# A change to a kernel

A Trainium2 kernel in raw Bass. Each change is traced through the code before it is run; then its result is given, and at the end why.

## The inputs

The reference program's inputs, by name, type and shape:

~~~text
x: float32 [16, 256, 128, 128]
L0_conv_w1: float32 [256, 256]
L0_conv_b1: float32 [256]
L0_conv_w2: float32 [256, 256]
L0_conv_b2: float32 [256]
L1_conv_attn_w1: float32 [64, 256]
L1_conv_attn_w2: float32 [256, 64]
L1_conv_refine_w: float32 [256, 1, 3, 3]
L1_conv_refine_b: float32 [256]
~~~

## The kernel

This version passes the check below. Parts that the changes do not touch are left out, as marked.

~~~python
from contextlib import ExitStack
import concourse.bass as bass
from concourse import mybir
ALU = mybir.AluOpType
ACT = mybir.ActivationFunctionType
F32 = mybir.dt.float32
AX_X = mybir.AxisListType.X
P = 128
# ... lines 9 to 16 stand in the diff
    HID = a1t.shape[1]
    GROUP = C // 32
    ROWS = 8
    CP = ROWS * W
    K = H // ROWS
    BANK = 512
# ... lines 23 to 30 stand in the diff
    x1v = x1_dram.rearrange("b (o p) n -> p (b o) n", p=P)
    with ExitStack() as ctx:
        def sb(name, shape):
            return ctx.enter_context(nc.sbuf_tensor(name, shape, F32))
        def sem(name):
            return ctx.enter_context(nc.semaphore(name))
        body = sb("body", [P, HALVES, H + 2, PITCH])
# ... lines 38 to 43 stand in the diff
        w1_s = sb("w1_s", [P, HALVES, C])
        w2_s = sb("w2_s", [P, HALVES, C])
        att1 = sb("att1", [P, HALVES, HID])
        att2 = sb("att2", [HID, C])
        taps = sb("taps", [P, HALVES, 9])
        vecs = sb("vecs", [P, 3, HALVES])
# ... lines 50 to 60 stand in the diff
        u_total = sb("u_total", [P, 4])
        h_stats = sb("h_stats", [P, HALVES, 2 * K, 6])
        h_mv = sb("h_mv", [P, HALVES, 2])
# ... lines 64 to 68 left out
        neg_pivot = sb("neg_pivot", [P, 4])
# ... lines 70 to 76 left out
        grstd = sb("grstd", [P, 4])
# ... lines 78 to 82 left out
        attn = sb("attn", [P, HALVES])
        alpha = sb("alpha", [P, HALVES])
        padk = sb("padk", [P, HALVES])
        u_neg_pivot = sb("u_neg_pivot", [P, HALVES])
# ... lines 87 to 94 left out
        ps_conv = ctx.enter_context(nc.psum_tensor("ps_conv", [P, HALVES, CP], F32))
        ps_dw = ctx.enter_context(nc.psum_tensor("ps_dw", [P, HALVES, CP], F32))
# ... lines 97 to 99 left out
        ps_at = ps_conv[:, 1, BANK:BANK + 2]
        ps_b2 = ps_dw[:, 1, 0:2]
        const_loaded = sem("const_loaded")
        const_pool = sem("const_pool")
        const_dve = sem("const_dve")
        x_loaded = [sem(f"x_loaded{q}") for q in range(2)]
        stat_loaded = [sem(f"stat_loaded{q}") for q in range(2)]
        fin_loaded = [sem(f"fin_loaded{n}") for n in range(4)]
        out_stored = [sem(f"out_stored{n}") for n in range(4)]
        spilled = [sem(f"spilled{q}") for q in range(2)]
        conv1_done = sem("conv1_done")
        h_written = sem("h_written")
        conv2_done = sem("conv2_done")
# ... lines 113 to 118 stand in the diff
        x_pivot = sem("x_pivot")
        x_summed = sem("x_summed")
        relu_done = sem("relu_done")
        leaky_done = sem("leaky_done")
        out_ready = sem("out_ready")
        h_counted = sem("h_counted")
        h_chain = sem("h_chain")
# ... lines 126 to 131 stand in the diff
        H_STEPS = ["top", "aggr0", "aggr1", "ve", "rstd", "w0", "w1", "prod", "neg", "beta"]
# ... lines 133 to 148 stand in the diff
            return ap.rearrange("p (r w) -> p r w", w=W)
        block = ctx.enter_context(nc.Block())
        @block.sync
        def _(sp):
            for dst, src in ((w1_raw[:], w1t.rearrange("(o p) n -> p o n", p=P)),
# ... lines 154 to 158 left out
                sp.dma_start(dst, src).then_inc(const_loaded, 16)
# ... lines 160 to 167 left out
            def reload_fin(b, k, j, q):
                for o in range(HALVES):
                    sp.wait_ge(out_stored[2 * q + o], 16 * (b * (K // 2) + j))
                load_fin(b, k, q)
            def conv1_streams(b, final):
                with sp.Fori(1, K // 2) as j:
                    for q in range(2):
                        k = 2 * j + q
                        sp.wait_ge(conv1_done, b * 2 * K + 2 * (k - 1))
# ... lines 177 to 179 left out
                for q in range(2):
                    sp.wait_ge(conv1_done, b * 2 * K + 2 * (K - 1 + q))
                    load_x(b, q, q)
            def spill_x1(b, k, q):
                sp.wait_ge(x1_half, b * 2 * K + 2 * (k + 1))
                for o in range(HALVES):
                    sp.dma_start(x1v[:, bass.ds(b * HALVES + o, 1), bass.ds(k * CP, CP)]
                                 .rearrange("p a (r w) -> p (a r) w", w=W),
                                 rows(o, k * ROWS + 1, ROWS)).then_inc(spilled[q], 16)
            def conv2_streams(b, last):
# ... lines 190 to 193 left out
                        load_x(b, k + 2, q)
                for q in range(2):
                    spill_x1(b, K - 2 + q, q)
# ... lines 197 to 206 stand in the diff
            conv1_streams(0, False)
            conv2_streams(0, False)
            with sp.Fori(1, B - 1) as b:
                conv1_streams(b, True)
                conv2_streams(b, False)
            conv1_streams(B - 1, True)
# ... lines 213 to 217 left out
        def _(pool):
# ... lines 219 to 235 left out
            def group_rsqrts(n, with_x):
                pool.wait_ge(g_chain, after(G_STEPS, n, "ve"))
                power(grstd[:], tmp4[:], 4).then_inc(g_chain, 1)
                if with_x:
                    pool.wait_ge(x_chain, after(X_STEPS, n, "te"))
                    power(xr[:], xs_[:], 2).then_inc(x_chain, 1)
            def u_rsqrt(b):
                pool.wait_ge(u_chain, after(U_STEPS, b, "te"))
                power(uv[:, 4, :], uv[:, 3, :], 2).then_inc(u_chain, 1)
# ... lines 245 to 258 stand in the diff
                pe.wait_ge(x_loaded[q], 16 * (b * K + j + 1))
                for o in range(HALVES):
                    if not (isinstance(b, int) and isinstance(j, int) and b == 0 and j == 0 and q == 0):
                        pe.wait_ge(h_written, b * 2 * K + 4 * j + 2 * q + o - 1)
                    for n in range(2):
                        for i in range(HALVES):
                            mm = pe.matmul(ps_conv[:, o, n * BANK:(n + 1) * BANK],
# ... lines 266 to 268 left out
                    mm.then_inc(conv1_done, 1)
            def conv1_phase(b):
                pe.wait_ge(x_chain, after(X_STEPS, b, "bias"))
                if not isinstance(b, int):
                    pe.wait_ge(a_chain, after(A_STEPS, b - 1, "sigmoid"))
# ... lines 274 to 278 left out
            def conv2_weights(b):
                pe.wait_ge(h_chain, after(H_STEPS, b, "w1"))
                for o in range(HALVES):
                    for i in range(HALVES):
# ... lines 283 to 296 stand in the diff
                mm.then_inc(conv2_done, 1)
            def dw_half(b, k, o, edge=None):
# ... lines 299 to 310 stand in the diff
                    dw_half(b, k, o, edge)
            def group_product(n, dst, src, before):
                pe.wait_ge(g_chain, after(G_STEPS, n, before))
                pe.matmul(dst, group[:], src, start=True, stop=True).then_inc(g_chain, 1)
            def x_bias(n):
                pe.wait_ge(x_chain, after(X_STEPS, n, "w1"))
                for o in range(HALVES):
                    for i in range(HALVES):
                        mm = pe.matmul(ps_b1[:, o:o + 1], w1_s[:, i, o * P:(o + 1) * P],
                                       mean[:, i:i + 1], start=i == 0, stop=i == HALVES - 1)
                mm.then_inc(x_chain, 1)
            def attention_hidden(b):
                pe.wait_ge(a_chain, after(A_STEPS, b, "pool"))
                for i in range(HALVES):
                    mm = pe.matmul(ps_hid, att1[:, i, :], pooled[:, i:i + 1],
                                   start=i == 0, stop=i == HALVES - 1)
                mm.then_inc(a_chain, 1)
            def attention_out(b):
                pe.wait_ge(a_chain, after(A_STEPS, b, "leaky"))
                for o in range(HALVES):
                    mm = pe.matmul(ps_at[:, o:o + 1], att2[:, o * P:(o + 1) * P], hidden[:],
                                   start=True, stop=True)
# ... lines 333 to 358 stand in the diff
            group_product(0, ps_gm, mean[:], "mean")
            group_product(0, ps_gq, tmp4[:], "q")
            x_bias(0)
            conv1_phase(0)
            with pe.Fori(0, B - 1) as b:
                conv2_phase(b, False)
# ... lines 365 to 367 left out
        def _(act):
            def load_stat(b, k, q, wait=None):
                if wait is not None:
                    act.wait_ge(x_summed, wait)
                act.dma_start(stat_ring[:, q], xv[:, bass.ds(b * HALVES, HALVES), bass.ds(k * CP, CP)]
                              ).then_inc(stat_loaded[q], 16)
            def store_out(b, k, q, o):
# ... lines 375 to 482 stand in the diff
                                     ).then_inc(relu_done, 1)
            def write_h(b, k, o):
                act.wait_ge(conv1_done, b * 2 * K + 2 * k + o + 1)
                nc.scalar.activation(rows(o, k * ROWS + 1, ROWS), grid(ps_conv[:, o]), ACT.Relu,
                                     bias=bias1[:, o:o + 1]).then_inc(h_written, 1)
            def final_phase(b, conv1):
# ... lines 489 to 502 left out
                act.wait_ge(u_chain, after(U_STEPS, b, "rshift"))
# ... lines 504 to 511 left out
                for o in range(HALVES):
                    store_out(b, K - 1, 1, o)
# ... lines 514 to 526 stand in the diff
            with act.Fori(0, B - 1) as b:
                conv2_phase(b, False)
                final_phase(b, True)
            conv2_phase(B - 1, True)
            final_phase(B - 1, False)
            for n in range(4):
                act.wait_ge(out_stored[n], 16 * B * (K // 2))
        @block.vector
        def _(dve):
            V = nc.vector
            def step(chain, steps, n, name, make):
                at = steps.index(name)
                if not (at == 0):
                    dve.wait_ge(chain, n * len(steps) + at)
                make().then_inc(chain, 1)
# ... lines 542 to 561 left out
            def x_steps_to_weights(n):
                s = lambda name, make: step(x_chain, X_STEPS, n, name, make)
                dve.wait_ge(g_chain, after(G_STEPS, n, "rstd"))
# ... lines 565 to 567 left out
                dve.wait_ge(x_chain, after(X_STEPS, n, "rstd"))
                V.tensor_tensor(xs_[:], xr[:], grstd[:, 0:2], ALU.mult).then_inc(x_chain, 1)
# ... lines 570 to 574 left out
                s("bias", lambda: V.tensor_tensor(bias1[:], b1c, ps_b1, ALU.subtract))
# ... lines 576 to 579 left out
            def h_steps(b):
# ... lines 581 to 583 left out
                for i in range(HALVES):
                    V.bn_aggr(h_mv[:, i, :], h_stats[:, i].rearrange("p a b -> p (a b)")
                              ).then_inc(h_chain, 1)
                s("ve", lambda: V.tensor_scalar(h_ve[:], h_mv[:, :, 1], EPS, None, ALU.add))
                for i in range(HALVES):
                    s(f"w{i}", lambda i=i: V.tensor_scalar(w2_s[:, i, :], w2_raw[:, i, :],
                                                           h_rstd[:, i:i + 1], None, ALU.mult))
                s("neg", lambda: V.tensor_tensor(neg_beta2[:], ps_b2, b2c, ALU.subtract))
                s("beta", lambda: V.tensor_scalar(beta2[:], neg_beta2[:], -1.0, None, ALU.mult))
                dve.wait_ge(h_chain, after(H_STEPS, b, "beta"))
                V.tensor_copy(add_back[:, 2:4], beta2[:])
            def write_x1(b, j, q):
# ... lines 596 to 629 stand in the diff
                s("kcols", lambda: V.tensor_tensor(k_cols[:], edge_cols[:], wide, ALU.mult))
                corners = taps[:].rearrange("p o (y x) -> p o y x", x=3)[:, :, 0:3:2, 0:3:2]
# ... lines 632 to 645 stand in the diff
                n = H - ROWS
                lr = body[:, :, 0:n, 1:W + 1:W - 1]
                s("cols", lambda: V.tensor_tensor(lr, lr, k_cols[:].unsqueeze(2).to_broadcast([P, HALVES, n, 2]), ALU.add))
                c = body[:, :, 0, 1:W + 1:W - 1]
                s("corner", lambda: V.tensor_tensor(c, c, k_corner[:, :, 0, :], ALU.subtract))
            def last_edge_steps(b, o):
                s = lambda name, make: step(u_chain, U_STEPS, b, name, make)
                r = body[:, o, H - 1, 1:W + 1]
                dve.wait_ge(u_written, b * 2 * K + 2 * (K - 1) + o + 1)
                s(f"bottom{o}", lambda: V.tensor_scalar(r, r, k_rows[:, o, 1:2], None, ALU.add))
                lr = body[:, o, H - ROWS:H, 1:W + 1:W - 1]
                s(f"cols{o}", lambda: V.tensor_tensor(lr, lr, k_cols[:, o:o + 1, :].to_broadcast([P, ROWS, 2]), ALU.add))
                c = body[:, o, H - 1, 1:W + 1:W - 1]
                s(f"corner{o}", lambda: V.tensor_tensor(c, c, k_corner[:, o, 1, :], ALU.subtract))
            def u_steps(b):
# ... lines 661 to 666 stand in the diff
                s("var", lambda: V.scalar_tensor_tensor(out=v(1), in0=u_total[:, 2:4], scalar=1.0 / NPIX,
                                                        in1=v(1), op0=ALU.mult, op1=ALU.subtract))
                s("vt", lambda: V.scalar_tensor_tensor(out=v(3), in0=v(1), scalar=0.0, in1=alpha[:],
                                                       op0=ALU.max, op1=ALU.mult))
                s("vt2", lambda: V.tensor_tensor(v(3), v(3), alpha[:], ALU.mult))
# ... lines 672 to 676 left out
                dve.wait_ge(m_chain, after(M_STEPS, b, "d"))
# ... lines 678 to 685 left out
                s("last", lambda: V.tensor_tensor(out_shift[:], v(2), beta2[:], ALU.add))
            def conv2_phase(b, last):
                write_x1(b, 0, 0)
                write_x1(b, 0, 1)
                write_x1(b, 1, 0)
                write_u(b, 0, 0, 0, 0)
                write_u(b, 0, 0, 0, 1)
                write_x1(b, 1, 1)
                write_u(b, 1, 0, 1, 0)
                write_u(b, 1, 0, 1, 1)
                with dve.Fori(2, K // 2) as j:
                    for q in range(2):
                        write_x1(b, j, q)
# ... lines 699 to 724 stand in the diff
            def make_out(b, j, q):
                at = b * 2 * K + 4 * j + 2 * q
                for o in range(HALVES):
                    dve.wait_ge(relu_done, at + o + 1)
                    V.scalar_tensor_tensor(out=grid(ps_dw[:, o]), in0=rows(o, (2 * j + q) * ROWS, ROWS),
                                           scalar=slope_scale[:, o:o + 1], in1=grid(ps_dw[:, o]),
                                           op0=ALU.mult, op1=ALU.add).then_inc(leaky_done, 1)
                for o in range(HALVES):
                    dve.wait_ge(fin_loaded[2 * q + o], 16 * (b * (K // 2) + j + 1))
                    dve.wait_ge(leaky_done, at + o + 1)
                    V.scalar_tensor_tensor(out=fin_ring[:, q, o], in0=ps_dw[:, o],
                                           scalar=out_shift[:, o:o + 1], in1=fin_ring[:, q, o],
                                           op0=ALU.add, op1=ALU.add).then_inc(out_ready, 1)
            def count_h(b, j, q):
                for o in range(HALVES):
                    dve.wait_ge(h_written, b * 2 * K + 4 * j + 2 * q + o + 1)
                    for n in range(2):
                        k2 = 4 * j + 2 * q + n
                        ins = V.bn_stats(h_stats[:, o, bass.ds(k2, 1), :].rearrange("p a b -> p (a b)"),
                                         rows(o, 2 * (2 * j + q) * BROWS + 1 + n * BROWS, BROWS))
                    ins.then_inc(h_counted, 1)
            V.memset(part[:], 0.0).then_inc(const_dve, 1)
            V.memset(neg_pivot[:, 2:4], 0.0).then_inc(const_dve, 1)
            V.memset(add_back[:], 0.0).then_inc(const_dve, 1)
            V.memset(body[:], 0.0).then_inc(const_dve, 1)
# ... lines 750 to 756 stand in the diff
                         AX_X).then_inc(const_dve, 1)
# ... lines 758 to 765 stand in the diff
            x_steps_to_weights(0)
            x_steps_to_bias(0)
            u_pivot_step(0)
            with dve.Fori(0, K // 2) as j:
# ... lines 770 to 811 left out
~~~

## The check

Each version is built for the chip and then run in the instruction-level simulator with its race detector on. The run must end, and the outputs must be finite and agree with the reference within bounds. A version can fail by a data race, a semaphore race, a deadlock, NaN or inf, wrong values, a read of memory that it has not written, or a refusal by the build. The simulator fills memory that was never written with NaN and refuses most reads of bytes that still belong to an earlier tile.

## Change 1, to the kernel above

~~~diff
--- before.py
+++ after.py
@@ -9,8 +9,13 @@
 EPS = 1e-5
 SLOPE = 0.01
 TAPS = [(dy, dx) for dy in (-1, 0, 1) for dx in (-1, 0, 1)]
-PE_TAPS = [[4, 1, 7], [4, 1, 7]]
-DVE_TAPS = [[t for t in range(9) if t not in PE_TAPS[o]] for o in range(2)]
+SUMMED_TAPS = [[0, 2, 6], [0, 2, 6]]
+PE_TAPS = [[4, 1], [4, 1, 7]]
+PE_TAIL = [[4, 1, 7, 3], [4, 1, 7, 3]]
+def rest(pe_taps):
+    return [[t for t in range(9) if t not in pe_taps[o] + SUMMED_TAPS[o]] for o in range(2)]
+DVE_TAPS, DVE_TAIL = rest(PE_TAPS), rest(PE_TAIL)
+TAIL = 2
 def conv_preact_kernel(nc, x, w1t, b1, w2t, b2, a1t, a2t, rw, rb, out):
     B, C, H, W = x.shape
     HALVES = C // P
@@ -23,8 +28,8 @@
     BROWS = BANK // W
     NPIX = H * W
     PITCH = W + 2
-    NT = [len(DVE_TAPS[o]) for o in range(HALVES)]
-    assert HALVES == 2 and CP == 2 * BANK and K % 2 == 0
+    NSUM = len(SUMMED_TAPS[0])
+    assert H == W and HALVES == 2 and CP == 2 * BANK and K % 2 == 0
     xv = x.rearrange("b (o p) h w -> p (b o) (h w)", p=P)
     ov = out.rearrange("b (o p) h w -> p (b o) (h w)", p=P)
     x1_dram = nc.dram_tensor("x1_dram", [B, C, NPIX], F32, kind="Internal").ap()
@@ -38,6 +43,8 @@
         x_ring = sb("x_ring", [P, 2, HALVES, CP])
         stat_ring = sb("stat_ring", [P, 2, HALVES, CP])
         fin_ring = sb("fin_ring", [P, 2, HALVES, CP])
+        tap_part = [fin_ring[:, o, 0] for o in range(HALVES)]
+        tap_product = [fin_ring[:, o, 1] for o in range(HALVES)]
         unused = ctx.enter_context(nc.sbuf_tensor("unused", [P, 4, CP], mybir.dt.bfloat16))
         w1_raw = sb("w1_raw", [P, HALVES, C])
         w2_raw = sb("w2_raw", [P, HALVES, C])
@@ -50,11 +57,13 @@
         b1c, b2c, rbc = (vecs[:, i, :] for i in range(3))
         ident = sb("ident", [P, P])
         group = sb("group", [P, P])
-        diag = sb("diag", [P, HALVES, max(map(len, PE_TAPS)), P])
+        diag = sb("diag", [P, HALVES, len(PE_TAIL[0]), P])
         minus_half = sb("minus_half", [P, 4])
         tap_sum = sb("tap_sum", [P, HALVES])
         edge_rows = sb("edge_rows", [P, HALVES, 2])
         edge_cols = sb("edge_cols", [P, HALVES, 2])
+        edge_weight = sb("edge_weight", [P, HALVES])
+        corner_sum = sb("corner_sum", [P, HALVES])
         part = sb("part", [P, 8, K])
         total = sb("total", [P, 8])
         u_part = sb("u_part", [P, 4, K + 2])
@@ -113,6 +122,8 @@
         x1_half = sem("x1_half")
         x1_squared = sem("x1_squared")
         dw_products = sem("dw_products")
+        tap_multiplied = sem("tap_multiplied")
+        tap_summed = sem("tap_summed")
         tap_added = sem("tap_added")
         u_written = sem("u_written")
         u_summed = sem("u_summed")
@@ -126,6 +137,7 @@
         g_chain = sem("g_chain")
         x_chain = sem("x_chain")
         a_chain = sem("a_chain")
+        k_chain = sem("k_chain")
         u_chain = sem("u_chain")
         edge_summed = sem("edge_summed")
         m_chain = sem("m_chain")
@@ -133,16 +145,27 @@
         G_STEPS = ["total", "dm", "dm2", "var", "var0", "mean", "prod", "gmean", "dev", "dev2",
                    "q", "prod2", "ve", "rstd"]
         X_STEPS = ["t", "t2", "te", "rstd", "s", "w0", "w1", "prod", "bias", "pivots", "upivot"]
-        A_STEPS = ["pool", "hid", "copy", "leaky", "att", "sigmoid", "alpha", "k", "krows", "kcols",
-                   "kcorner", "kw", "akw", "c0"]
+        K_STEPS = ["k", "krows", "kcols", "kcorner", "ksum", "kpivot", "kw"]
+        A_STEPS = ["pool", "hid", "copy", "leaky", "att", "sigmoid", "alpha", "akw", "c0"]
         U_STEPS = ["top", "cols", "corner", "bottom0", "cols0", "corner0", "bottom1", "cols1",
                    "corner1", "total", "m", "m2", "var", "vt", "vt2", "te", "rstd", "rscale", "rshift",
                    "sscale", "oshift", "last"]
         M_STEPS = ["mean", "am", "mu", "d"]
         CONST_CLEARED = 4
-        CONST_DVE = CONST_CLEARED + sum(map(len, PE_TAPS)) + 3
+        CONST_DVE = CONST_CLEARED + sum(map(len, PE_TAIL)) + 6
         def after(steps, n, name):
             return n * len(steps) + steps.index(name) + 1
+        def taps_before(b, k, o):
+            each = [len(DVE_TAPS[i]) for i in range(HALVES)]
+            tail = [len(DVE_TAIL[i]) for i in range(HALVES)]
+            whole = (K - TAIL) * sum(each)
+            if isinstance(k, int) and k >= K - TAIL:
+                return b * (whole + TAIL * sum(tail)) + whole + (k - K + TAIL) * sum(tail) + o * tail[0]
+            return b * (whole + TAIL * sum(tail)) + k * sum(each) + o * each[0]
+        def products_before(b, k, o):
+            return (b * K + k) * 2 * NSUM + o * NSUM
+        def sums_before(b, k, o):
+            return (b * K + k) * 2 * (NSUM - 1) + o * (NSUM - 1)
         def rows(o, first, count, c0=1, cn=W):
             return body[:, o, bass.ds(first, count), c0:c0 + cn]
         def grid(ap):
@@ -197,10 +220,8 @@
                     if not last:
                         load_x(b + 1, q, q)
                 for q in range(2):
+                    sp.wait_ge(tap_added, taps_before(b, K - 1, q) + 1)
                     sp.wait_ge(spilled[q], 32 * (b + 1) * (K // 2))
-                    for o in range(HALVES):
-                        if not (isinstance(b, int) and b == 0):
-                            sp.wait_ge(out_stored[2 * q + o], 16 * b * (K // 2))
                     load_fin(b, q, q)
             for q in range(2):
                 load_x(0, q, q)
@@ -245,14 +266,27 @@
             def h_rsqrt(b):
                 pool.wait_ge(h_chain, after(H_STEPS, b, "ve"))
                 power(h_rstd[:], h_ve[:], 2).then_inc(h_chain, 1)
+            def sum_taps(b, k, o):
+                for m in range(1, NSUM):
+                    pool.wait_ge(tap_multiplied, products_before(b, k, o) + m + 1)
+                    if m > 1:
+                        pool.wait_ge(tap_summed, sums_before(b, k, o) + m - 1)
+                    nc.gpsimd.tensor_tensor(tap_part[o], tap_part[o], tap_product[o], ALU.add
+                                            ).then_inc(tap_summed, 1)
+            def conv2_phase(b, with_x):
+                with pool.Fori(0, K - 1) as k:
+                    for o in range(HALVES):
+                        sum_taps(b, k, o)
+                sum_taps(b, K - 1, 0)
+                group_rsqrts(b + 1, with_x)
+                sum_taps(b, K - 1, 1)
+                u_rsqrt(b)
             group_rsqrts(0, True)
             h_rsqrt(0)
             with pool.Fori(0, B - 1) as b:
-                group_rsqrts(b + 1, True)
-                u_rsqrt(b)
+                conv2_phase(b, True)
                 h_rsqrt(b + 1)
-            group_rsqrts(B, False)
-            u_rsqrt(B - 1)
+            conv2_phase(B - 1, False)
         @block.tensor
         def _(pe):
             def conv1_chunk(b, j, q):
@@ -283,14 +317,18 @@
                         mm = pe.matmul(ps_b2[:, o:o + 1], w2_s[:, i, o * P:(o + 1) * P],
                                        h_mv[:, i, 0:1], start=i == 0, stop=i == HALVES - 1)
                 mm.then_inc(h_chain, 1)
-            def conv2_chunk(b, j, q, first=False):
-                k = 2 * j + q
-                if not first:
-                    pe.wait_ge(x1_half, b * 2 * K + 2 * k)
-                for o in range(HALVES):
+            def conv2_chunk(b, k):
+                ps = ps_dw if isinstance(k, int) and k == 1 else ps_conv
+                for o in range(HALVES):
+                    if isinstance(k, int) and k == 1:
+                        pe.wait_ge(h_chain, after(H_STEPS, b, "neg"))
+                    elif isinstance(k, int) and k == 2:
+                        pe.wait_ge(x1_half, b * 2 * K + o + 1)
+                    elif not (isinstance(k, int) and k == 0):
+                        pe.wait_ge(x1_half, b * 2 * K + 2 * k + o - 1)
                     for n in range(2):
                         for i in range(HALVES):
-                            mm = pe.matmul(ps_conv[:, o, n * BANK:(n + 1) * BANK],
+                            mm = pe.matmul(ps[:, o, n * BANK:(n + 1) * BANK],
                                            w2_s[:, i, o * P:(o + 1) * P],
                                            rows(i, k * ROWS + 1 + n * BROWS, BROWS),
                                            start=i == 0, stop=i == HALVES - 1)
@@ -299,12 +337,13 @@
                 pe.wait_ge(x1_half, b * 2 * K + 2 * (k + (1 if edge == "last" else 2)))
                 if edge != "first":
                     pe.wait_ge(u_written, b * 2 * K + 2 * k + o - 1)
+                mine = PE_TAIL[o] if isinstance(k, int) and k >= K - TAIL else PE_TAPS[o]
                 for n in range(2):
-                    for m, t in enumerate(PE_TAPS[o]):
+                    for m, t in enumerate(mine):
                         dy, dx = TAPS[t]
                         mm = pe.matmul(ps_dw[:, o, n * BANK:(n + 1) * BANK], diag[:, o, m],
                                        rows(o, k * ROWS + 1 + dy + n * BROWS, BROWS, 1 + dx),
-                                       start=m == 0, stop=m == len(PE_TAPS[o]) - 1)
+                                       start=m == 0, stop=m == len(mine) - 1)
                 mm.then_inc(dw_products, 1)
             def dw_chunk(b, k, edge=None):
                 for o in range(HALVES):
@@ -333,26 +372,24 @@
                 mm.then_inc(a_chain, 1)
             def conv2_phase(b, last):
                 conv2_weights(b)
-                conv2_chunk(b, 0, 0, first=True)
-                conv2_chunk(b, 0, 1)
-                conv2_chunk(b, 1, 0)
+                for k in range(3):
+                    conv2_chunk(b, k)
                 dw_chunk(b, 0, "first")
-                conv2_chunk(b, 1, 1)
+                conv2_chunk(b, 3)
                 dw_chunk(b, 1)
-                with pe.Fori(2, K // 2) as j:
-                    for q in range(2):
-                        conv2_chunk(b, j, q)
-                        dw_chunk(b, 2 * j + q - 2)
+                with pe.Fori(4, K) as k:
+                    conv2_chunk(b, k)
+                    dw_chunk(b, k - 2)
                 dw_half(b, K - 2, 0)
                 group_product(b + 1, ps_gm, mean[:], "mean")
+                dw_half(b, K - 2, 1)
                 group_product(b + 1, ps_gq, tmp4[:], "q")
-                dw_half(b, K - 2, 1)
+                dw_half(b, K - 1, 0, "last")
                 if not last:
                     x_bias(b + 1)
                 attention_hidden(b)
-                dw_half(b, K - 1, 0, "last")
+                dw_half(b, K - 1, 1, "last")
                 attention_out(b)
-                dw_half(b, K - 1, 1, "last")
             pe.wait_ge(const_pool, 6)
             pe.wait_ge(const_loaded, 16 * 8)
             pe.wait_ge(const_dve, CONST_DVE)
@@ -375,108 +412,135 @@
                 act.wait_ge(out_ready, b * 2 * K + 2 * k + o + 1)
                 act.dma_start(ov[:, bass.ds(b * HALVES + o, 1), bass.ds(k * CP, CP)],
                               fin_ring[:, q, o:o + 1]).then_inc(out_stored[2 * q + o], 16)
-            def x_sums(b, j, q, freed=None):
-                act.wait_ge(stat_loaded[q], 16 * (b * (K // 2) + j + 1))
-                k = 2 * j + q
-                if freed is None:
-                    nc.scalar.mul(neg_pivot[:, 0:2], stat_ring[:, 0, :, 0], -1.0).then_inc(x_pivot, 1)
-                    act.wait_ge(x_pivot, b + 1)
-                for o in range(HALVES):
-                    src = stat_ring[:, q, o, :]
-                    if freed is not None:
-                        freed(o)
-                    nc.scalar.activation(unused[:, 2 + o], src, ACT.Identity,
-                                         accum_out=part[:, o, bass.ds(k, 1)])
-                    nc.scalar.activation(src, src, ACT.Square,
-                                         bias=neg_pivot[:, o:o + 1],
-                                         accum_out=part[:, 4 + o, bass.ds(k, 1)]).then_inc(x_summed, 1)
             def after_x(b, k, o):
-                act.wait_ge(x_summed, b * 2 * K + 2 * k + o + 1)
+                act.wait_ge(x_summed, b * 4 * K + 4 * k + HALVES + o + 1)
             def after_u(b, k, o):
                 act.wait_ge(u_summed, b * 2 * K + 2 * k + o + 1)
             def after_x1(b, k, o):
                 act.wait_ge(x1_squared, b * 2 * K + 2 * k + o + 1)
-            def x1_squares(b, k, freed):
-                for o in range(HALVES):
-                    act.wait_ge(x1_half, b * 2 * K + 2 * k + o + 1)
+            def x_pivots(b):
+                act.wait_ge(stat_loaded[0], 16 * (b * (K // 2) + 1))
+                nc.scalar.mul(neg_pivot[:, 0:2], stat_ring[:, 0, :, 0], -1.0).then_inc(x_pivot, 1)
+                act.wait_ge(x_pivot, b + 1)
+            def x_sums(b, j, q):
+                act.wait_ge(stat_loaded[q], 16 * (b * (K // 2) + j + 1))
+                for o in range(HALVES):
+                    src = stat_ring[:, q, o, :]
+                    nc.scalar.activation(src, src, ACT.Identity,
+                                         accum_out=part[:, o, bass.ds(2 * j + q, 1)]
+                                         ).then_inc(x_summed, 1)
+            def x_squares(b, j, q, freed=None):
+                k = 2 * j + q
+                for o in range(HALVES):
+                    act.wait_ge(x_summed, b * 4 * K + 4 * k + o + 1)
                     if freed is not None:
                         freed(o)
+                    nc.scalar.activation(unused[:, 2 + o], stat_ring[:, q, o, :], ACT.Square,
+                                         bias=neg_pivot[:, o:o + 1],
+                                         accum_out=part[:, 4 + o, bass.ds(k, 1)]).then_inc(x_summed, 1)
+            def x1_squares(b, k):
+                for o in range(HALVES):
+                    act.wait_ge(x1_half, b * 2 * K + 2 * k + o + 1)
+                    if not (isinstance(k, int) and k == 0):
+                        after_x1(b, k - 1, o)
                     nc.scalar.activation(grid(unused[:, o]), rows(o, k * ROWS + 1, ROWS), ACT.Square,
                                          bias=neg_pivot[:, 2 + o:3 + o],
                                          accum_out=part[:, 6 + o, bass.ds(k, 1)]).then_inc(x1_squared, 1)
-            def u_sums(b, k, freed, skip_top=0):
+            def u_squares(b, k, freed, skip_top=0):
                 n = ROWS - skip_top
                 for o in range(HALVES):
                     act.wait_ge(u_written, b * 2 * K + 2 * k + o + 1)
                     freed(o)
-                    src = rows(o, k * ROWS + skip_top, n, 2, W - 2)
-                    for m, func in enumerate((ACT.Identity, ACT.Square)):
-                        dst = unused[:, 2 * (1 - o) + m]
-                        made = nc.scalar.activation(grid(dst)[:, 0:n, 0:W - 2], src, func,
-                                                    bias=u_neg_pivot[:, o:o + 1],
-                                                    accum_out=u_part[:, 2 * m + o, bass.ds(k, 1)])
-                    made.then_inc(u_summed, 1)
+                    nc.scalar.activation(grid(unused[:, 2 + o])[:, 0:n, 0:W - 2],
+                                         rows(o, k * ROWS + skip_top, n, 2, W - 2), ACT.Square,
+                                         bias=u_neg_pivot[:, o:o + 1],
+                                         accum_out=u_part[:, 2 + o, bass.ds(k, 1)]
+                                         ).then_inc(u_summed, 1)
+            def multiply_taps(b, k, o, numbers):
+                for m in numbers:
+                    dy, dx = TAPS[SUMMED_TAPS[o][m]]
+                    if m == 0:
+                        if not (isinstance(k, int) and k == K - 1):
+                            act.wait_ge(x1_half, b * 2 * K + 2 * (k + 1) + o + 1)
+                        if not (isinstance(k, int) and k == 0):
+                            act.wait_ge(tap_added, taps_before(b, k - 1, o) + 1)
+                        else:
+                            for n in range(2):
+                                act.wait_ge(out_stored[2 * o + n], 16 * b * (K // 2))
+                    if m > 1:
+                        act.wait_ge(tap_summed, sums_before(b, k, o) + m - 1)
+                    nc.scalar.activation(grid(tap_part[o] if m == 0 else tap_product[o]),
+                                         rows(o, k * ROWS + 1 + dy, ROWS, 1 + dx), ACT.Copy,
+                                         scale=taps[:, o, SUMMED_TAPS[o][m]:SUMMED_TAPS[o][m] + 1]
+                                         ).then_inc(tap_multiplied, 1)
             def conv2_phase(b, last):
-                def u_freed(k):
-                    def freed(o):
-                        if o == 1:
-                            after_x1(b, k + 3, 1)
-                        elif not last:
-                            after_x(b + 1, k + 2, 1)
-                        elif not isinstance(k, int):
-                            after_u(b, k - 1, 0)
-                    return freed
-                def x_sums_next(j, q, freed):
+                def step(k, j, q, u_k, freed_u, skip_top=0, multiply=True):
+                    x1_squares(b, k)
+                    if multiply:
+                        multiply_taps(b, k - 1, 0, [0, 1])
+                    if u_k is not None:
+                        u_squares(b, u_k, freed_u, skip_top)
+                    if multiply:
+                        multiply_taps(b, k - 1, 0, range(2, NSUM))
                     if not last:
-                        x_sums(b + 1, j, q, freed)
+                        x_sums(b + 1, j, q)
+                    if multiply:
+                        multiply_taps(b, k - 1, 1, [0, 1])
+                    if not last:
+                        x_squares(b + 1, j, q, (lambda o: after_u(b, u_k, o)) if u_k is not None else
+                                  (lambda o: after_x(b + 1, k - 1, o)) if k else None)
+                    if multiply:
+                        multiply_taps(b, k - 1, 1, range(2, NSUM))
                 if not last:
                     for q in range(2):
-                        load_stat(b + 1, q, q, (b + 1) * 2 * K)
-                x1_squares(b, 0, None)
-                x_sums_next(0, 0, None)
-                x_sums_next(0, 1, lambda o: after_x(b + 1, 0, o))
-                x1_squares(b, 1, lambda o: after_x1(b, 0, o))
+                        load_stat(b + 1, q, q, (b + 1) * 4 * K)
+                    x_pivots(b + 1)
+                step(0, 0, 0, None, None, multiply=False)
                 if not last:
-                    for q in range(2):
-                        load_stat(b + 1, 2 + q, q, (b + 1) * 2 * K + 2 * (q + 1))
-                x1_squares(b, 2, lambda o: after_x1(b, 1, o))
-                x_sums_next(1, 0, lambda o: after_x(b + 1, 1, o))
-                x1_squares(b, 3, lambda o: after_x1(b, 2, o))
-                u_sums(b, 0, u_freed(0), skip_top=1)
-                x_sums_next(1, 1, lambda o: after_u(b, 0, 0))
+                    load_stat(b + 1, 2, 0, (b + 1) * 4 * K + 4)
+                step(1, 0, 1, None, None)
+                if not last:
+                    load_stat(b + 1, 3, 1, (b + 1) * 4 * K + 8)
+                step(2, 1, 0, None, None)
+                if not last:
+                    load_stat(b + 1, 4, 0, (b + 1) * 4 * K + 12)
+                step(3, 1, 1, 0, lambda o: None if last else after_x(b + 1, 2, o), skip_top=1)
                 with act.Fori(2, K // 2) as j:
                     for q in range(2):
                         k = 2 * j + q
                         if not last:
-                            load_stat(b + 1, k, q, (b + 1) * 2 * K + 2 * (k - 1))
-                        x1_squares(b, k, lambda o: after_u(b, k - 4, 1))
-                        u_sums(b, k - 3, u_freed(k - 3))
-                        x_sums_next(j, q, lambda o: after_u(b, k - 3, 0))
-                u_sums(b, K - 3, lambda o: after_x(b + 1, K - 1, 1) if o == 0 and not last
-                       else after_u(b, K - 4, o))
-                u_sums(b, K - 2, lambda o: after_u(b, K - 3, o))
-                act.wait_ge(a_chain, after(A_STEPS, b, "att"))
-                nc.scalar.activation(attn[:], ps_at, ACT.Sigmoid).then_inc(a_chain, 1)
+                            if q == 1:
+                                load_stat(b + 1, k, q, (b + 1) * 4 * K + 4 * (k - 1))
+                            else:
+                                load_stat(b + 1, k, q, (b + 1) * 4 * K + 4 * (k - 1))
+                        step(k, j, q, k - 3, lambda o: after_u(b, k - 4, o) if last
+                             else after_x(b + 1, k - 1, o))
+                multiply_taps(b, K - 1, 0, [0, 1])
+                u_squares(b, K - 3, lambda o: after_u(b, K - 4, o) if last
+                          else after_x(b + 1, K - 1, o))
+                multiply_taps(b, K - 1, 0, range(2, NSUM))
+                multiply_taps(b, K - 1, 1, [0, 1])
+                u_squares(b, K - 2, lambda o: after_u(b, K - 3, o))
+                multiply_taps(b, K - 1, 1, range(2, NSUM))
                 act.wait_ge(u_chain, after(U_STEPS, b, "corner"))
                 after_u(b, K - 2, 1)
                 for o in range(HALVES):
                     top = rows(o, 0, 1)
                     left_right = body[:, o, 1:H - ROWS, 1:W + 1:W - 1]
                     for n, (src, r, w) in enumerate(((top, 1, W), (left_right, H - ROWS - 1, 2))):
-                        for m, func in enumerate((ACT.Identity, ACT.Square)):
-                            dst = unused[:, 2 * n + m, o * 2 * W:o * 2 * W + r * w]
-                            made = nc.scalar.activation(dst.rearrange("p (r w) -> p r w", w=w), src, func,
-                                                        bias=u_neg_pivot[:, o:o + 1],
-                                                        accum_out=u_part[:, 2 * m + o, K + n:K + n + 1])
+                        dst = unused[:, 2 + n, o * 2 * W:o * 2 * W + r * w]
+                        made = nc.scalar.activation(dst.rearrange("p (r w) -> p r w", w=w), src,
+                                                    ACT.Square, bias=u_neg_pivot[:, o:o + 1],
+                                                    accum_out=u_part[:, 2 + o, K + n:K + n + 1])
                 made.then_inc(edge_summed, 1)
+                act.wait_ge(a_chain, after(A_STEPS, b, "att"))
+                nc.scalar.activation(attn[:], ps_at, ACT.Sigmoid).then_inc(a_chain, 1)
                 act.wait_ge(edge_summed, b + 1)
                 for o in range(HALVES):
                     act.wait_ge(u_chain, after(U_STEPS, b, f"corner{o}"))
-                    for m, func in enumerate((ACT.Identity, ACT.Square)):
-                        made = nc.scalar.activation(grid(unused[:, 2 * o + m]), rows(o, H - ROWS, ROWS),
-                                                    func, bias=u_neg_pivot[:, o:o + 1],
-                                                    accum_out=u_part[:, 2 * m + o, K - 1:K])
-                    made.then_inc(u_summed, 1)
+                    nc.scalar.activation(grid(unused[:, 2 + o]), rows(o, H - ROWS, ROWS),
+                                         ACT.Square, bias=u_neg_pivot[:, o:o + 1],
+                                         accum_out=u_part[:, 2 + o, K - 1:K]).then_inc(u_summed, 1)
             def relu_u(b, k, o):
                 nc.scalar.activation(grid(ps_dw[:, o]), rows(o, k * ROWS, ROWS), ACT.Relu,
                                      bias=relu_shift[:, o:o + 1], scale=relu_scale[:, o:o + 1]
@@ -514,13 +578,17 @@
             act.wait_ge(const_dve, CONST_CLEARED)
             for q in range(2):
                 load_stat(0, q, q)
+            x_pivots(0)
             x_sums(0, 0, 0)
-            x_sums(0, 0, 1, lambda o: after_x(0, 0, o))
+            x_squares(0, 0, 0)
+            x_sums(0, 0, 1)
+            x_squares(0, 0, 1, lambda o: after_x(0, 0, o))
             with act.Fori(1, K // 2) as j:
                 for q in range(2):
-                    load_stat(0, 2 * j + q, q, 2 * (2 * j + q - 1))
+                    load_stat(0, 2 * j + q, q, 4 * (2 * j + q - 1))
                 for q in range(2):
-                    x_sums(0, j, q, lambda o: after_x(0, 2 * j + q - 1, o))
+                    x_sums(0, j, q)
+                    x_squares(0, j, q, lambda o: after_x(0, 2 * j + q - 1, o))
             with act.Fori(0, K) as k:
                 for o in range(HALVES):
                     write_h(0, k, o)
@@ -596,34 +664,41 @@
                 k = 2 * j + q
                 dve.wait_ge(conv2_done, b * K + k + 1)
                 dve.wait_ge(x_loaded[q], 16 * (b * K + K // 2 + j + 1))
-                for o in range(HALVES):
-                    V.scalar_tensor_tensor(out=rows(o, k * ROWS + 1, ROWS), in0=grid(ps_conv[:, o]),
+                ps = ps_dw if isinstance(k, int) and k == 1 else ps_conv
+                for o in range(HALVES):
+                    V.scalar_tensor_tensor(out=rows(o, k * ROWS + 1, ROWS), in0=grid(ps[:, o]),
                                            scalar=neg_beta2[:, o:o + 1], in1=grid(x_ring[:, q, o]),
                                            op0=ALU.max, op1=ALU.add,
                                            accum_out=part[:, 2 + o, bass.ds(k, 1)]).then_inc(x1_half, 1)
             def write_u(b, k, j, q, o):
                 dve.wait_ge(dw_products, b * 2 * K + 2 * k + o + 1)
-                dve.wait_ge(x1_squared, b * 2 * K + 2 * k + o + 1)
-                dve.wait_ge(spilled[q], 32 * (b * (K // 2) + j + 1))
-                before = o * (NT[0] - 1)
-                for m, t in enumerate(DVE_TAPS[o]):
+                dve.wait_ge(tap_summed, sums_before(b, k, o) + NSUM - 1)
+                V.tensor_tensor(ps_dw[:, o], ps_dw[:, o], tap_part[o], ALU.add).then_inc(tap_added, 1)
+                mine = DVE_TAIL[o] if isinstance(k, int) and k >= K - TAIL else DVE_TAPS[o]
+                for m, t in enumerate(mine):
                     dy, dx = TAPS[t]
-                    final = m == NT[o] - 1
-                    if m > 0:
-                        dve.wait_ge(tap_added, (b * K + k) * (NT[0] + NT[1] - 2) + before + m)
-                    ins = V.scalar_tensor_tensor(
-                        out=rows(o, k * ROWS, ROWS) if final else grid(ps_dw[:, o]),
-                        in0=rows(o, k * ROWS + 1 + dy, ROWS, 1 + dx), scalar=taps[:, o, t:t + 1],
-                        in1=grid(ps_dw[:, o]), op0=ALU.mult, op1=ALU.add)
-                    ins.then_inc(u_written if final else tap_added, 1)
+                    src = rows(o, k * ROWS + 1 + dy, ROWS, 1 + dx)
+                    if m == len(mine) - 1:
+                        dve.wait_ge(x1_squared, b * 2 * K + 2 * k + o + 1)
+                        dve.wait_ge(spilled[q], 32 * (b * (K // 2) + j + 1))
+                    dve.wait_ge(tap_added, taps_before(b, k, o) + m + 1)
+                    if m == len(mine) - 1:
+                        V.scalar_tensor_tensor(out=rows(o, k * ROWS, ROWS), in0=src,
+                                               scalar=taps[:, o, t:t + 1], in1=grid(ps_dw[:, o]),
+                                               op0=ALU.mult, op1=ALU.add,
+                                               accum_out=u_part[:, o, bass.ds(k, 1)]
+                                               ).then_inc(u_written, 1)
+                    else:
+                        V.scalar_tensor_tensor(out=grid(ps_dw[:, o]), in0=src,
+                                               scalar=taps[:, o, t:t + 1], in1=grid(ps_dw[:, o]),
+                                               op0=ALU.mult, op1=ALU.add).then_inc(tap_added, 1)
             def hidden_steps(b):
                 s = lambda name, make: step(a_chain, A_STEPS, b, name, make)
                 s("copy", lambda: V.tensor_copy(hidden_raw[:], ps_hid))
                 s("leaky", lambda: V.scalar_tensor_tensor(out=hidden[:], in0=hidden_raw[:], scalar=SLOPE,
                                                           in1=hidden_raw[:], op0=ALU.mult, op1=ALU.max))
-            def a_steps_to_end(b):
-                s = lambda name, make: step(a_chain, A_STEPS, b, name, make)
-                s("alpha", lambda: V.tensor_tensor(alpha[:], attn[:], grstd[:, 2:4], ALU.mult))
+            def k_steps(b):
+                s = lambda name, make: step(k_chain, K_STEPS, b, name, make)
                 s("k", lambda: V.tensor_tensor(padk[:], gmean[:, 2:4], beta2[:], ALU.subtract))
                 wide = padk[:].unsqueeze(2).to_broadcast([P, HALVES, 2])
                 s("krows", lambda: V.tensor_tensor(k_rows[:], edge_rows[:], wide, ALU.mult))
@@ -632,14 +707,20 @@
                 s("kcorner", lambda: V.tensor_tensor(
                     k_corner[:], corners,
                     padk[:].unsqueeze(2).unsqueeze(3).to_broadcast([P, HALVES, 2, 2]), ALU.mult))
+                s("ksum", lambda: V.tensor_tensor(u_part[:, 0:2, K], padk[:], edge_weight[:], ALU.mult))
+                s("kpivot", lambda: V.tensor_scalar(u_part[:, 0:2, K + 1], u_neg_pivot[:],
+                                                    float(NPIX), None, ALU.mult))
                 s("kw", lambda: V.tensor_tensor(v(5), padk[:], tap_sum[:], ALU.mult))
+            def a_steps_to_end(b):
+                s = lambda name, make: step(a_chain, A_STEPS, b, name, make)
+                s("alpha", lambda: V.tensor_tensor(alpha[:], attn[:], grstd[:, 2:4], ALU.mult))
                 s("akw", lambda: V.tensor_tensor(v(5), v(5), alpha[:], ALU.mult))
                 s("c0", lambda: V.tensor_tensor(v(5), rbc, v(5), ALU.subtract))
             def v(i):
                 return uv[:, i, :]
             def edge_steps(b):
                 s = lambda name, make: step(u_chain, U_STEPS, b, name, make)
-                dve.wait_ge(a_chain, after(A_STEPS, b, "c0"))
+                dve.wait_ge(k_chain, after(K_STEPS, b, "kw"))
                 dve.wait_ge(u_summed, b * 2 * K + 2 * (K - 1))
                 t = body[:, :, 0, 1:W + 1]
                 s("top", lambda: V.tensor_tensor(t, t, k_rows[:, :, 0:1].to_broadcast([P, HALVES, W]), ALU.add))
@@ -661,6 +742,7 @@
                 s = lambda name, make: step(u_chain, U_STEPS, b, name, make)
                 side = lambda name, make: step(m_chain, M_STEPS, b, name, make)
                 dve.wait_ge(u_summed, (b + 1) * 2 * K)
+                dve.wait_ge(a_chain, after(A_STEPS, b, "c0"))
                 s("total", lambda: V.reduce_sum(u_total[:], u_part[:], AX_X))
                 s("m", lambda: V.tensor_scalar(v(0), u_total[:, 0:2], 1.0 / NPIX, None, ALU.mult))
                 s("m2", lambda: V.tensor_tensor(v(1), v(0), v(0), ALU.mult))
@@ -699,26 +781,27 @@
                         for o in range(HALVES):
                             write_u(b, 2 * j + q - 2, j - 1, q, o)
                 dve.wait_ge(x1_squared, (b + 1) * 2 * K)
-                dve.wait_ge(x_summed, (b + 2) * 2 * K if not last else B * 2 * K)
+                dve.wait_ge(x_summed, (b + 2) * 4 * K if not last else B * 4 * K)
                 g_steps_to_mean(b + 1)
+                write_u(b, K - 2, K // 2 - 1, 0, 0)
                 g_steps_to_q(b + 1)
+                k_steps(b)
+                write_u(b, K - 2, K // 2 - 1, 0, 1)
                 g_steps_to_ve(b + 1)
-                write_u(b, K - 2, K // 2 - 1, 0, 0)
                 dve.wait_ge(g_chain, after(G_STEPS, b + 1, "rstd"))
                 step(a_chain, A_STEPS, b, "pool",
                      lambda: V.tensor_tensor(pooled[:], dev[:, 2:4], grstd[:, 2:4], ALU.mult))
                 if not last:
                     x_steps_to_weights(b + 1)
-                write_u(b, K - 2, K // 2 - 1, 0, 1)
+                write_u(b, K - 1, K // 2 - 1, 1, 0)
                 hidden_steps(b)
                 if not last:
                     x_steps_to_bias(b + 1)
-                write_u(b, K - 1, K // 2 - 1, 1, 0)
-                a_steps_to_end(b)
                 edge_steps(b)
                 last_edge_steps(b, 0)
                 write_u(b, K - 1, K // 2 - 1, 1, 1)
                 last_edge_steps(b, 1)
+                a_steps_to_end(b)
                 u_steps(b)
                 if not last:
                     u_pivot_step(b + 1)
@@ -750,7 +833,7 @@
             dve.wait_ge(const_loaded, 16 * 8)
             dve.wait_ge(const_pool, 6)
             for o in range(HALVES):
-                for m, t in enumerate(PE_TAPS[o]):
+                for m, t in enumerate(PE_TAIL[o]):
                     V.tensor_scalar(diag[:, o, m, :], ident[:], taps[:, o, t:t + 1], None, ALU.mult
                                     ).then_inc(const_dve, 1)
             V.reduce_sum(edge_rows[:], taps[:].rearrange("p o (y x) -> p o y x", x=3)[:, :, 0:3:2, :],
@@ -758,8 +841,20 @@
             V.reduce_sum(edge_cols[:], taps[:].rearrange("p o (y x) -> p o x y", x=3)[:, :, 0:3:2, :],
                          AX_X).then_inc(const_dve, 1)
             V.reduce_sum(tap_sum[:], taps[:], AX_X).then_inc(const_dve, 1)
-            dve.wait_ge(const_dve, CONST_DVE)
-            dve.wait_ge(x_summed, 2 * K)
+            for o in range(HALVES):
+                V.reduce_sum(corner_sum[:, o:o + 1],
+                             taps[:, o].rearrange("p (y x) -> p y x", x=3)[:, 0:3:2, 0:3:2],
+                             mybir.AxisListType.XY).then_inc(const_dve, 1)
+            dve.wait_ge(const_dve, CONST_DVE - 1)
+            V.tensor_tensor(edge_weight[:], edge_rows[:, :, 0], edge_rows[:, :, 1], ALU.add).then_inc(const_dve, 1)
+            for i in range(2):
+                dve.wait_ge(const_dve, CONST_DVE + i)
+                V.tensor_tensor(edge_weight[:], edge_weight[:], edge_cols[:, :, i], ALU.add).then_inc(const_dve, 1)
+            dve.wait_ge(const_dve, CONST_DVE + 2)
+            V.scalar_tensor_tensor(out=edge_weight[:], in0=edge_weight[:], scalar=float(W), in1=corner_sum[:],
+                                   op0=ALU.mult, op1=ALU.subtract).then_inc(const_dve, 1)
+            dve.wait_ge(const_dve, CONST_DVE + 3)
+            dve.wait_ge(x_summed, 4 * K)
             g_steps_to_mean(0)
             g_steps_to_q(0)
             g_steps_to_ve(0)
~~~

### Trace

1. Diff in order.
- Tap tables: `SUMMED_TAPS`, `PE_TAIL`, `DVE_TAIL`, `TAIL`. `fin_ring` is aliased as `tap_part`, `tap_product`; `diag` grows to four matrices; `edge_weight`, `corner_sum` are added.
- Semaphores `tap_multiplied`, `tap_summed`, `k_chain`; `CONST_DVE`; counting helpers.
- SP: new wait before `load_fin`. Pool: `sum_taps` and a reordered phase.
- PE: `conv2_chunk` puts k=1 in `ps_dw`; the tail is reordered.
- ACT: x sums split, tap products, new `stat_ring` prefetch.
- DVE: `write_u` accumulates into `u_part`; `k_steps` is split off.
- Setup: `edge_weight` and its waits.

2. Setup counts. `CONST_DVE = 4 + 8 + 6 = 18`. Increments before the first `edge_weight` add: 4 clears, 8 diagonals, 3 edge/tap sums, 2 corner sums, making 17, which is `CONST_DVE - 1`. The following adds reach 18, 19, 20 and the last operation 21; the waits are 18, 19, 20, 21. Every input is written first. This closes.

3. Tap tables by hand. Half 0 leaves DVE taps 3, 5, 7, 8 (four), half 1 leaves 3, 5, 8 (three), and the tail leaves 5, 8 in each. `write_u` increments `tap_added` once for the add and len-1 times for middle taps, so 4, 3 and 2. `taps_before` uses 7k+4o, then 4 per tail chunk. The symbolic calls reach at most K-3 on DVE; `multiply_taps(b, k - 1, ...)` with k=K-1 asks for `taps_before(b, K-3, o)`. No symbolic index enters the tail. The counts agree.

4. Can `tap_product` be overwritten before Pool reads it? ACT waits `sums_before + m - 1` before m=2, which is Pool's first add. Pool's m=1 waits for two products, and m=2 for three plus its own first sum. The next chunk's m=0 waits `taps_before(b, k - 1, o) + 1`, after DVE has read `tap_part`. At k=0 the wait on `out_stored[2 * o + n]` covers both halves of that ring slot. `load_fin(b, q, q)` waits for the K-1 read of the same slot. Pool operands are all SBUF, and DVE's add has one PSUM input, which the Trainium skill's PSUM page allows. This closes.

5. Do the products read rows that DVE has replaced by u? Chunk k reads from body row 8k to 8k+9; u for k-1 ends at row 8k-1. The wait `2 * (k + 1) + o + 1` supplies the lower neighbour, and DVE's own u write follows `tap_summed`. The rows are safe.

6. PSUM reuse. k=1 writes `ps_dw` after `"neg"`, which follows the read of `ps_b2`. k=2 waits `o + 1`, chunk 0's release of `ps_conv`; k=3 waits 5+o, chunk 2's release. `dw_chunk(b, 0, "first")` waits for four `x1_half` counts, so chunk 1 is out of `ps_dw`. Halves occupy different banks. This closes.

7. Possible tail cycle: Pool performs `sum_taps(K-1,0)`, then `group_rsqrts`, while DVE waits for `rstd` before `write_u(K-1,0)`. ACT's products for (K-1,0) need only `write_u(K-2,0)`, issued before `g_steps_to_q`. PE gives `dw_half(K-2,1)` before the gq product, matching DVE's order. Sigmoid follows the edge squares, which need only `corner`; `a_steps_to_end` comes after that. No cycle appears.

8. Sum of u. The `ksum` column adds `padk * edge_weight`, equal to both rows and both columns times W less the corners, with H==W asserted. `kpivot` restores NPIX times the pivot. The squares keep their edge columns K and K+1. `"dev"` inside `g_steps_to_q` waits for `gmean` before `"k"` reads it. The values agree.

9. x statistics count. Two sums and two squares per chunk give 4; `after_x` uses 4k+2+o+1. Scratch `unused[:, 2 + o]` alternates between x squares and u squares with the preceding operation awaited each time. Counts are consistent.

10. `stat_ring` prefetch, phase not last. Loads issued: chunks 0 and 1; after step 0 chunk 2 in slot 0 (wait +4); after step 1 chunk 3 in slot 1 (wait +8); after step 2 `load_stat(b + 1, 4, 0, (b + 1) * 4 * K + 12)`. Is chunk 4 loaded again? `act.Fori(2, K // 2)` begins with j=2, q=0, k=4. Its `q == 1` branch and its else branch carry identical calls, so the else branch issues `load_stat(b + 1, 4, 0, ... + 4 * 3)`. That is the same chunk, slot and threshold, +12.

11. Does anything between the two calls order them? Step 3 works on slot 1: `x_sums(b+1, 1, 1)` waits `stat_loaded[1]`. Its other waits concern `x1_half`, taps, u and `x_summed`. None waits on `stat_loaded[0]` after the first chunk 4 load. Both DMAs write all of `stat_ring[:, 0]`. The Trainium skill's DMA page states that two DMAs on one queue are not ordered and only a completion semaphore orders them. Two unordered writes to the same SBUF bytes therefore exist.

12. Reader of that slot, relative to the batch base: slot 0 loads 0, 2, 4, 4 give 64. `x_sums` for k=4, j=2 waits 48. Increments of either copy can meet it, and the in-place Identity then reads and writes bytes the other DMA may still write. At k=6 the threshold is +20, loading chunk 6; its reader waits 64, which the duplicate already supplies. So ACT also meets the chunk 6 write without a wait. With CP = 8W = 1024, W=H=128 and K=16, so these trips exist; `Fori(0, B - 1)` enters the phase whenever B is above one.

13. Space: `diag` adds 1 KiB per partition and the new vectors a few bytes; no large growth.

14. Weighing. The tap, PSUM and tail changes close. The double load of chunk 4 is certain in the first non-last phase. The overlapping DMA writes come at the second issue, before the `stat_loaded[0]` wait that could be met by mixed increments, and before any wrong sum reaches an output. The forecast is a data race on `stat_ring[:, 0]`, with a semaphore race on `stat_loaded[0]` as the near alternative.

Verdict before the run: it fails with a data race (chance of passing: 4 in 100).

### Result

The version failed with a data race.

~~~text
RaceCondition: Single-core race (core 0)
WRITE(stat_ring) without proper synchronization with prior op WRITE(stat_ring) that updates stat_loaded0 to 176, but this WRITE only waited on stat_loaded0 >= 160. Both are SDMA packets (numbered per (queue, engine) ring, over the whole run, in the order their producers registered them): prior is packets on HWDGE queue of Activation (qActDynamicHW) engines 0,1,2,3,4,5,6,7,8,9,10,11,12,13,14,15 (#20 on engine 0); current is packets on HWDGE queue of Activation (qActDynamicHW) engines 0,1,2,3,4,5,6,7,8,9,10,11,12,13,14,15 (#21 on engine 0): same ring (engine 0), but no packet from #20 up to (not [cut]
Prior Instruction I-2020 : ACT DMACopy out=[dt.float32@stat_ring_set:[[4096, 128], [1024, 2], [1, 1024]], R64[Activation_bcreg0_lo:Activation_bcreg0_hi]] in=[dt.float32@in_x_set:R[Activation_tmp_2018][[16384, 128], [2097152, 2], [1, 1024]], R64[Activation_bcreg0_lo:Activation_bcreg0_hi]] queue=qActDynamicHW mode=Copy oob_is_err=True cce_op=AluOpType.bypass single_packet=False ant_dge_precooked=True  update:S[stat_loaded0]+=16
Current Instruction I-2098 : ACT DMACopy out=[dt.float32@stat_ring_set:[[4096, 128], [1024, 2], [1, 1024]], R64[Activation_bcreg0_lo:Activation_bcreg0_hi]] in=[dt.float32@in_x_set:R[Activation_tmp_2096][[16384, 128], [2097152, 2], [1, 1024]], R64[Activation_bcreg0_lo:Activation_bcreg0_hi]] queue=qActDynamicHW mode=Copy oob_is_err=True cce_op=AluOpType.bypass single_packet=False ant_dge_precooked=True  update:S[stat_loaded0]+=16
~~~

## Trying a fix

Steps 10 and 11 found it. With K = 16, batch 0 leaves `stat_loaded0` at 128; chunks 0 and 2 make 160, the count the current write waited on. Prior packet #20, to 176, is the early chunk 4 load; current #21 is its repeat at `j = 2`, `q = 0`. The message is cut afterwards.

~~~diff
--- before.py
+++ after.py
@@ -503,6 +503,4 @@
                     load_stat(b + 1, 3, 1, (b + 1) * 4 * K + 8)
                 step(2, 1, 0, None, None)
-                if not last:
-                    load_stat(b + 1, 4, 0, (b + 1) * 4 * K + 12)
                 step(3, 1, 1, 0, lambda o: None if last else after_x(b + 1, 2, o), skip_top=1)
                 with act.Fori(2, K // 2) as j:
~~~

Each chunk from 4 on is now loaded once, by the loop, after `x_summed` has counted its slot's previous user. Slot 0 reaches 48 above the batch base at chunk 4 and 64 at chunk 6, as `x_sums` expects. No count or space is added. A later fault in the new tap sums or the tail could have been hidden by this stop, but their counts and waits agree on the printed lines, so a pass is likely. Chance of passing: 86 in 100.

The patched version passed the check.

The pass confirms that the second load of chunk 4 was the only fault this check meets; the patched version was not run on a chip. The patch cures it: the loop alone loads chunk 4. That load is now issued after the instructions of `step(3, ...)` instead of before them. Keeping the early call and skipping the loop's load at `j = 2`, `q = 0` would be the other place. The two identical branches remain.

## Why change 1 failed

The deciding rule is from the Trainium skill's DMA page: one queue does not order the writes of two DMAs, and the wait on a completion semaphore does. Before the change only chunks 0 to 3 were loaded ahead of the loop, which began at 4, so each chunk had one load behind its own `x_summed` wait.

A chip would be exposed too. The two copies carry the same chunk, and the in-place `ACT.Identity` should keep its values. But the extra 16 lets chunk 6's reader and later slot-0 readers pass at least one load early, so stale statistics are possible (not run).

The trace in hindsight. The forecast was right. Step 10 decided it by running j=2, q=0 and finding the same chunk, slot and threshold; step 11 found no wait between the calls.

Step 7: "need only `write_u(K-2,0)`" is false. The m=2 product also waits on `tap_summed`, Pool's first sum, which needs only two products, so no cycle follows. The edge squares, said to need only `corner`, also wait on `after_u(b, K - 2, 1)`, ACT's own earlier squares; that adds no cycle either.

Step 11: "Its other waits concern `x1_half`, taps, u and `x_summed`" omits `x1_squared`, through `after_x1`.

Step 8's "waits for `gmean`" rests on the left-out body of `g_steps_to_q`.

The pass of the patched version settles the tap, PSUM and tail doubts for this check. The second fault named, early passing on `stat_loaded[0]`, is absent there.

To carry over. When a change adds prefetch DMAs by hand ahead of a loop, list chunk, slot and semaphore total for each load through the loop's first trips, and check that no slot is loaded again before its earlier load has been waited for, and that each reader's threshold needs its own load.
